# A change to a kernel

A Trainium2 kernel in Tile. Each change is traced through the code before it is run; then its result is given, and at the end why.

## The inputs

From the reference program:

~~~python
kernel_name = 'mk_perceiver_d2_seqx_r4_5ff850'
~~~

The reference program's inputs, by name, type and shape:

~~~text
x: float32 [64, 32, 256]
ctx_1024: float32 [64, 257, 256]
mask_BxSxS2_ik1: int32 [64, 32, 257]
L0_xattn_wq: float32 [256, 256]
L0_xattn_wk: float32 [256, 256]
L0_xattn_wv: float32 [256, 256]
L0_xattn_w_out: float32 [256, 256]
L0_attn_W1: float32 [256, 1536]
L0_attn_b1: float32 [1536]
L0_attn_W2: float32 [512, 256]
L0_attn_b2: float32 [256]
L0_attn_init_h: float32 [512]
L0_ffn_Wg: float32 [256, 8]
L0_ffn_W1: float32 [8, 256, 1024]
L0_ffn_b1: float32 [8, 1024]
L0_ffn_W2: float32 [8, 1024, 256]
L0_ffn_b2: float32 [8, 256]
L0_ffn_Ws1: float32 [256, 1024]
L0_ffn_bs1: float32 [1024]
L0_ffn_Ws2: float32 [1024, 256]
L0_ffn_bs2: float32 [256]
L1_xattn_wq: float32 [256, 256]
L1_xattn_bq: float32 [256]
L1_xattn_wk: float32 [256, 256]
L1_xattn_bk: float32 [256]
L1_xattn_wv: float32 [256, 256]
L1_xattn_bv: float32 [256]
L1_attn_Wq: float32 [256, 256]
L1_attn_bq: float32 [256]
L1_attn_Wk: float32 [256, 256]
L1_attn_bk: float32 [256]
L1_attn_Wv: float32 [256, 256]
L1_attn_bv: float32 [256]
L1_ffn_gate_w: float32 [16, 256]
L1_ffn_gate_bias: float32 [16]
L1_ffn_w1: float32 [16, 192, 256]
L1_ffn_w2: float32 [16, 256, 192]
L1_ffn_w3: float32 [16, 192, 256]
L1_ffn_ws1: float32 [192, 256]
L1_ffn_ws2: float32 [256, 192]
L1_ffn_ws3: float32 [192, 256]
~~~

## The kernel

This version passes the check below. Parts that the changes do not touch are left out, as marked.

~~~python
from contextlib import ExitStack
from types import SimpleNamespace
import numpy as np
import concourse.bass as bass
import concourse.tile as tile
from concourse import mybir
F32 = mybir.dt.float32
F32R = mybir.dt.float32r
I32 = mybir.dt.int32
U32 = mybir.dt.uint32
AF = mybir.ActivationFunctionType
ALU = mybir.AluOpType
AX = mybir.AxisListType
P = 128
B, S, D, KEYS = 64, 32, 256, 257
T = B * S
NT = T // P
NB = T // 512
KP = 258
EPS = 1e-5
NONE = 4096
ROUND = 1.5 * 2 ** 23
LN2 = 0.693359375, -2.12194440e-4
def f(ap):
    return ap.bitcast(F32)
# ... lines 26 to 48 left out
COFF, CARR = _consts()
def _kt(w):
    k, n = w.shape
    return np.ascontiguousarray(w.reshape(k // P, P, n).transpose(1, 0, 2))
def layouts(i):
# ... lines 54 to 70 left out
    def ffn1(u1, u3, u2):
        u1, u3, u2 = u1.T, u3.T, u2.T
        up = _kt(np.concatenate([u1[:, :P], u3[:, :P], u1[:, P:], u3[:, P:]], 1))
        dn = np.zeros((P, 2, D), np.float32)
        dn[:, 0] = u2[:P]
        dn[64:, 1] = u2[P:]
        return np.concatenate([up.reshape(P, 768), dn.reshape(P, 512)], 1)
# ... lines 78 to 84 left out
    def ffn0(a, c):
        return np.stack([_kt(a).reshape(P, 2, 1024)[:, 0], _kt(a).reshape(P, 2, 1024)[:, 1],
                         _kt(c).reshape(P, 2, 1024)[:, 0], _kt(c).reshape(P, 2, 1024)[:, 1]], 0)
# ... lines 88 to 90 left out
    o["m0_b2"] = i["L0_ffn_b2"]
    o["m0_sw"] = ffn0(ws1, ws2)
    o["m0_sb1"] = np.ascontiguousarray(i["L0_ffn_bs1"].reshape(8, P).T)
    o["m0_sb2"] = i["L0_ffn_bs2"].reshape(1, D)
    o["gru_w1"] = _kt(i["L0_attn_W1"])
# ... lines 96 to 100 left out
def split(k, pool, src, shape, tag, eng_l=None, bufs=None):
    nc = k.nc
    h = pool.tile(shape, F32R, name=tag + "H", tag=tag + "H", bufs=bufs)
    l = pool.tile(shape, F32R, name=tag + "L", tag=tag + "L", bufs=bufs)
    nc.scalar.copy(h, src)
    (eng_l or nc.vector).tensor_tensor(l, src, f(h), ALU.subtract)
    return h, l
def mm3(nc, out, chunks):
    n = len(chunks)
    for c, (lh, ll, rh, rl) in enumerate(chunks):
        nc.tensor.matmul(out, lhsT=ll, rhs=rh, start=(c == 0), stop=False)
        nc.tensor.matmul(out, lhsT=lh, rhs=rl, start=False, stop=False)
        last = nc.tensor.matmul(out, lhsT=lh, rhs=rh, start=False, stop=(c == n - 1))
    return last
def consts(k, pool, first, last):
    lo, hi = COFF[first][0], sum(COFF[last])
    c = pool.tile([P, hi - lo], F32, name="c_" + first)
    k.nc.sync.dma_start(out=c, in_=k.a["consts"][:, lo:hi])
    for n, (o, w) in COFF.items():
        if lo <= o < hi:
            setattr(k, n, c[:, o - lo:o - lo + w])
def setup(tc, ctx, a):
    nc = tc.nc
    k = SimpleNamespace(nc=nc, tc=tc, a=a)
    k.cp = ctx.enter_context(tc.tile_pool(name="const", bufs=1))
    k.ps = ctx.enter_context(tc.tile_pool(name="ps", bufs=1, space=bass.MemoryType.PSUM))
    k.tags, k.banks = {}, {"mm": [7]}
    k.dram = ctx.enter_context(tc.tile_pool(name="dram", bufs=1, space=bass.MemoryType.DRAM))
    k.xp = ctx.enter_context(tc.tile_pool(name="xp", bufs=1))
    k.xnp = ctx.enter_context(tc.tile_pool(name="xnp", bufs=1))
    k.lnp = ctx.enter_context(tc.tile_pool(name="lnp", bufs=3))
    consts(k, k.cp, "ident", "b4")
    k.nhalf = k.cp.tile([P, 1], F32, name="nhalf")
# ... lines 134 to 136 left out
    for t in range(NT):
        k.x.append(k.xp.tile([P, D], F32, name=f"x{t}"))
# ... lines 139 to 143 left out
def load_x(k, n):
    for t in range(k.loaded, n):
        k.nc.sync.dma_start(out=k.x[t], in_=k.a["x"][bass.ts(t, P), :])
    k.loaded = max(n, k.loaded)
def after(k, later, earlier):
    k.tc.add_manual_dep(
        later.ins, earlier.ins.name,
        mybir.DependencyInfo(mybir.DependencyClass.NoSync, mybir.DependencyReason.DATA), reason="order")
def table(k, number):
    load = k.nc.scalar.add_instruction(mybir.InstLoadActFuncSet(
        name=k.nc.get_next_instruction_name(), engine=mybir.EngineType.Activation, act_func_set_id=number))
    for i in k.group[1:] if k.group else ():
        after(k, load, i)
    k.group = [load]
def act(k, *args, **kw):
    i = k.nc.scalar.activation(*args, **kw)
    after(k, i, k.group[0])
    k.group.append(i)
EXPLN, SIGMOID, SILU = 6, 2, 18
def begin(k, tags):
    k.banks, at = {}, 0
    for tag, n in dict([*tags.values(), ("mm", 8 - sum(dict(tags.values()).values()))]).items():
        k.banks[tag] = list(range(at, at + n))
        at += n
    k.tags = {name: tag for name, (tag, _) in tags.items()}
    k.xnT, k.nxt = k.nxt, {}
def psum(k, name):
    turn = k.banks[k.tags.get(name, "mm")]
    turn.append(turn.pop(0))
    return k.ps.tile([P, 512], F32, name=name, tag=f"bank{turn[-1]}")
def layernorm(k, tiles, mult=None, places=None):
# ... lines 175 to 177 left out
    mv = k.lnp.tile([P, n, 2], F32, name=f"ln_mv{n}")
    for i, t in enumerate(tiles):
        st = k.lnp.tile([P, 6], F32, name="ln_st")
        nc.vector.bn_stats(st, k.x[t])
        nc.vector.bn_aggr(mv[:, i, :], st)
    ve = k.lnp.tile([P, n], F32, name=f"ln_ve{n}")
    rs = k.lnp.tile([P, n], F32, name=f"ln_rs{n}")
    nc.vector.tensor_scalar(ve, mv[:, :, 1], EPS, None, ALU.add)
    if k.newton:
        ln = k.lnp.tile([P, n], F32, name=f"ln_ln{n}")
# ... lines 188 to 192 left out
        nc.vector.tensor_tensor(rs, rs, ve, ALU.mult)
    else:
        k.pow = nc.gpsimd.tensor_tensor(rs, ve, k.nhalf.to_broadcast([P, n]), ALU.pow)
    if mult is not None:
        rs2 = k.lnp.tile([P, 1], F32, name="ln_rs2")
# ... lines 198 to 200 left out
    for i, t in enumerate(tiles):
        xn = (places[i] if places else k.lnp.tile([P, D + 5], F32, name="ln_xn", bufs=4))[:, :D]
        nc.vector.tensor_scalar(xn, k.x[t], mv[:, i, 0:1], rs[:, i:i + 1], ALU.subtract, ALU.mult)
        out.append(xn)
    return out
def ln_T(k, tiles, mult=None, into=None, slots=(0, 1, 2, 3), places=None):
    into = k.nxt if into is None else into
    nc = k.nc
    tiles = [tiles] if isinstance(tiles, int) else tiles
    xns = layernorm(k, tiles, mult, places)
    for t, xn in zip(tiles, xns):
        tb, ti = divmod(t, 4)
        if ti == 0:
            pool = k.xnp if slots[tb] < 4 else k.xnp4
            into[tb] = tuple(pool.tile([P, 2, 512], F32R, name=f"xn{v}{slots[tb]}") for v in "HL")
        h, l = into[tb]
# ... lines 217 to 221 left out
def xattn0(k, tail=None, meanwhile=None):
    nc, tc, a = k.nc, k.tc, k.a
    with ExitStack() as es:
        begin(k, {"pk": ("A", 2), "pv": ("A", 2), "psc": ("B", 2), "ptp": ("C", 2), "pav": ("D", 1)})
        wp = es.enter_context(tc.tile_pool(name="x0w", bufs=1))
        pp = es.enter_context(tc.tile_pool(name="x0", bufs=3))
        vlast = wp.tile([P, B, 2], F32, name="vlast")
        ncl = wp.tile([P, 2, B], F32, name="nclT")
        def last_values(wv):
            cl = wp.tile([P, 2, B], F32, name="clT")
            nc.scalar.dma_start(out=cl, in_=a["clastT"])
            nc.gpsimd.tensor_scalar(ncl, cl, -1.0, None, ALU.mult)
            pv = psum(k, "pvl")[:, :2 * B].rearrange("p (e b) -> p e b", e=2)
            for e in range(2):
                for d in range(2):
                    nc.tensor.matmul(pv[:, e, :], lhsT=wv[:, d, bass.ts(e, P)], rhs=cl[:, d, :],
                                     start=(d == 0), stop=(d == 1))
            nc.vector.tensor_copy(vlast, pv.rearrange("p e b -> p b e"))
        w = []
        for j in (1, 2, 0, 3):
            raw = wp.tile([P, 2, D], F32, name="w_x0", bufs=2)
            nc.scalar.dma_start(out=raw, in_=a["w_x0"][:, j])
            w.append((raw, split(k, wp, raw, [P, 2, D], f"w_x0_{j}", nc.vector)))
            if j == 2:
                last_values(raw)
        (kH, kL), (vH, vL), (qH, qL), (oH, oL) = [v for _, v in w]
        mdram = k.dram.tile([T, KEYS], F32, name="mdram")
        def prep(t):
            mi = pp.tile([P, KEYS], I32, name="mi", bufs=1)
            nc.sync.dma_start(out=mi, in_=a["mask"][bass.ts(t, P), :])
            eq = pp.tile([P, KEYS], F32, name="meq", bufs=2)
            nc.vector.tensor_scalar(eq, mi, 1.0, None, ALU.is_equal)
            keep = pp.tile([P, 1], F32, name="keep")
# ... lines 255 to 261 left out
        def qproj(tb):
            h, l = k.xnT[tb]
            Q = (pp.tile([P, 2, 512], F32R, name="QH", bufs=2), pp.tile([P, 2, 512], F32R, name="QL", bufs=2))
            for e in range(2):
                es_ = bass.ts(e, P)
                ps = psum(k, "pq")
                mm3(nc, ps, [(qH[:, d, es_], qL[:, d, es_], h[:, d, :], l[:, d, :]) for d in range(2)])
                nc.scalar.mul(Q[0][:, e, :], ps, -0.25)
                nc.vector.scalar_tensor_tensor(Q[1][:, e, :], ps, -0.25, f(Q[0][:, e, :]), ALU.mult, ALU.subtract)
            return Q
        def project(b, Q):
            ct = pp.tile([P, 2, KP], F32, name="ct", bufs=2)
            k.ct = nc.sync.dma_start(out=ct, in_=a["ctxT"][b])
            if b % 4 == 0:
                mbt[b // 4] = pp.tile([P, 4, KEYS], F32, name="mb", bufs=2)
# ... lines 277 to 280 left out
            cH = pp.tile([P, 2, KP], F32R, name="cxH", bufs=2)
            cL = pp.tile([P, 2, KP], F32R, name="cxL", bufs=2)
            for d in range(2):
                nc.scalar.activation(cH[:, d, :], ct[:, d, :], AF.Identity, bias=ncl[:, d, b:b + 1])
                if d == 0:
                    nc.vector.scalar_tensor_tensor(cL[:, d, :], ct[:, d, :], ncl[:, d, b:b + 1], f(cH[:, d, :]),
                                                   ALU.add, ALU.subtract)
                else:
                    nc.gpsimd.tensor_scalar(ct[:, d, :], ct[:, d, :], ncl[:, d, b:b + 1], None, ALU.add)
                    nc.gpsimd.tensor_tensor(cL[:, d, :], ct[:, d, :], f(cH[:, d, :]), ALU.subtract)
            kT = (pp.tile([P, 2, KP], F32R, name="KH", bufs=3), pp.tile([P, 2, KP], F32R, name="KL", bufs=3))
# ... lines 292 to 297 left out
            v = pp.tile([P, 2, D], F32, name="V", bufs=4)
# ... lines 299 to 305 left out
            for part, nm in zip(Q, ("qbH", "qbL")):
                qt = pp.tile([P, 2, 8, S], F32R, name=nm, bufs=2)
                nc.gpsimd.tensor_tensor(
                    qt, f(part[:, :, qs]).unsqueeze(2).to_broadcast([P, 2, 8, S]),
                    k.hm.unsqueeze(1).unsqueeze(3).to_broadcast([P, 2, 8, S]), ALU.mult)
                qb.append(qt)
            return mb, kT, v, qb
        def score(mb, kT, qb):
            sm = pp.tile([P, 4, KEYS], F32, name="sm", bufs=3)
            pr = sm
            nm = pp.tile([P, 4], F32, name="nmax")
            su = pp.tile([P, 4], F32, name="ssum")
# ... lines 318 to 328 left out
            rs = pp.tile([P, 4], F32, name="rsum")
# ... lines 330 to 333 left out
        def weigh(b, pr, v, av):
            bi = b % 4
            pT = pp.tile([P, 2, 512], F32, name="pT", bufs=1)
            for kt in range(2):
# ... lines 338 to 340 left out
                if kt == 0:
                    nc.scalar.copy(pT[:, kt, :], ps)
                else:
                    nc.vector.tensor_copy(pT[:, kt, :], ps)
            for p in range(8):
# ... lines 346 to 349 left out
        def finish(t, av):
            av4 = av.rearrange("p b j (r q) -> p (b j) r q", r=2)
            o = pp.tile([P, 8, S], F32, name="oT", bufs=1)
            nc.vector.tensor_scalar(o, av4[:, :, 0, :], k.pm[:, 0:1], None, ALU.mult)
            nc.vector.scalar_tensor_tensor(o, av4[:, :, 1, :], k.pm[:, 1:2], o, ALU.mult, ALU.add)
            vl = vlast[:, bass.ts(t, 4), :].rearrange("p b j -> p (b j)")
            nc.gpsimd.tensor_tensor(o, o, vl.unsqueeze(2).to_broadcast([P, 8, S]), ALU.add)
            o = o.rearrange("p (b j) q -> p j b q", j=2)
            h = pp.tile([P, 2, 4, S], F32R, name="ooH", bufs=1)
            l = pp.tile([P, 2, 4, S], F32R, name="ooL", bufs=1)
            nc.scalar.copy(h, o)
            nc.vector.tensor_tensor(l, o, f(h), ALU.subtract)
            h, l = (v.rearrange("p j b q -> p j (b q)") for v in (h, l))
            ps = psum(k, "po")[:, :D]
            mm3(nc, ps, [(h[:, j, :], l[:, j, :], oH[:, j, :], oL[:, j, :]) for j in range(2)])
            nc.vector.tensor_tensor(k.x[t], k.x[t], ps, ALU.add)
            if tail:
                tail(t)
        st, av, Q, mbt = {}, {}, {}, {}
        FIRST, STEP, QAT = 2, 3, 14
# ... lines 370 to 397 left out
def gru_weights(k, wp):
    nc, a = k.nc, k.a
    w = SimpleNamespace(up=[], down=[])
    src = a["gru_w1"].rearrange("p d (m n) -> p d m n", n=P)
    for g in range(3):
        for d in range(2):
            raw = wp.tile([P, 4, P], F32, name="gwraw", bufs=2)
            nc.sync.dma_start(out=raw, in_=src[:, d, 4 * g:4 * g + 4, :])
            h, l = (wp.tile([P, 4, P], F32R, name=f"gw1_{g}{d}{v}") for v in "HL")
            nc.scalar.mul(h, raw, -1.0 if g else 1.0)
            if g:
                nc.vector.scalar_tensor_tensor(l, raw, -1.0, f(h), ALU.mult, ALU.subtract)
            else:
                nc.gpsimd.tensor_tensor(l, raw, f(h), ALU.subtract)
            w.up.append((h, l))
    for i in range(2):
        raw = wp.tile([P, 4, P], F32, name="gwraw", bufs=2).rearrange("p m n -> p (m n)").rearrange("p (j n) -> p j n", j=2)
        nc.sync.dma_start(out=raw, in_=a["gru_w2"][:, 2 * i:2 * i + 2, :])
        w.down.append(split(k, wp, raw, [P, 2, D], f"gw2_{i}", nc.gpsimd))
    w.b1 = wp.tile([P, 12], F32, name="gb1")
    nc.sync.dma_start(out=w.b1, in_=a["gru_b1"])
    w.b2 = wp.tile([P, D], F32, name="gb2")
    nc.sync.dma_start(out=w.b2, in_=a["gru_b2"].partition_broadcast(P))
    w.h0 = wp.tile([P, 4], F32, name="gh0")
    nc.sync.dma_start(out=w.h0, in_=a["gru_h0"])
    w.nb1 = wp.tile([P, 12], F32, name="gnb1")
    nc.vector.tensor_scalar(w.nb1, w.b1, -1.0, None, ALU.mult)
    w.hb1 = wp.tile([P, 4], F32, name="ghb1")
    nc.vector.tensor_scalar(w.hb1, w.b1[:, 0:4], 0.5, None, ALU.add)
    return w
def gru(k, w, tail=None):
    nc, tc, a = k.nc, k.tc, k.a
    with ExitStack() as es:
        begin(k, {"pf": ("A", 2), "pi": ("B", 2), "ph": ("C", 1), "py": ("D", 1), "plog": ("R", 1), "prank": ("R", 1)})
        pp = es.enter_context(tc.tile_pool(name="g", bufs=2))
        g0 = pp.tile([P, 4], F32, name="gg0", bufs=1)
        z = {}
        def proj(tb, m, name):
            h, l = k.xnT[tb]
            ps = psum(k, name)
            mm3(nc, ps, [(w.up[m // 4 * 2 + d][0][:, m % 4, :], w.up[m // 4 * 2 + d][1][:, m % 4, :], h[:, d, :], l[:, d, :])
                         for d in range(2)])
            return ps
        def gates(tb):
            for t in range(4 * tb, 4 * tb + 4):
                nc.gpsimd.tensor_tensor(k.x[t], k.x[t], w.b2, ALU.add)
            for j in range(4):
                ab = pp.tile([P, 2, 512], F32, name="gab")
# ... lines 446 to 450 left out
                ln = pp.tile([P, 2, 512], F32, name="gln")
# ... lines 452 to 455 left out
                z[tb, j] = pp.tile([P, 512], F32, name="gz", bufs=9)
                nc.gpsimd.tensor_tensor(z[tb, j], ln[:, 0, :], ln[:, 1, :], ALU.subtract)
        def recur(tb):
            hs = []
            for j in range(4):
                ph = proj(tb, j, "ph")
                av = pp.tile([P, 512], F32, name="ga")
                bv = pp.tile([P, 512], F32, name="gb")
                g = pp.tile([P, 512], F32, name="gg")
                zt = z.pop((tb, j))
                act(k, av, zt, AF.Sigmoid, scale=-1.0)
                act(k, bv, zt, AF.Sigmoid)
                act(k, g, ph, AF.Sigmoid, bias=w.b1[:, j:j + 1])
                nc.vector.scalar_tensor_tensor(g, ph, w.hb1[:, j:j + 1], g, ALU.add, ALU.max)
                nc.gpsimd.tensor_tensor(g, g, bv, ALU.mult)
# ... lines 471 to 474 left out
                h = pp.tile([P, 512], F32, name="gh")
                nc.vector.tensor_tensor_scan(h, av, g, 0.0, ALU.mult, ALU.add)
                hs.append(split(k, pp, h, [P, 512], "ghs", bufs=6))
            for ti in range(4):
                t = 4 * tb + ti
# ... lines 480 to 488 left out
        g0s = pp.tile([P, 4], F32, name="g0s", bufs=1)
        g0h = pp.tile([P, 4], F32, name="g0h", bufs=1)
# ... lines 491 to 500 left out
def width(K):
    return D + 2 * K + 1
def most(K, E):
    return K * T // 256 + E - 1
def clear(k, pool):
    k.slots = {E: k.dram.tile([most(K, E) * 256, width(K)], F32, name=f"slots{E}") for K, E in ((2, 8), (4, 16))}
    zero = pool.tile([P, width(4)], F32, name="r_zero")
    k.nc.gpsimd.memset(zero, 0.0)
    for to in k.slots.values():
        w = 2 * to.shape[1]
        to = to.rearrange("(p n) w -> p (n w)", p=P)
        for i in range(to.shape[1] // w):
            yield
            dma = k.nc.sync.dma_start(out=to[:, bass.ts(i, w)].rearrange("p (n w) -> p n w", n=2),
                                      in_=zero[:, :w // 2].unsqueeze(1).to_broadcast([P, 2, w // 2]))
            after(k, dma, k.ct)
class Router:
    def __init__(self, k, pool, K, E, gate):
        nc = k.nc
        self.k, self.pool, self.K, self.E, self.slots = k, pool, K, E, k.slots[E]
        self.W, self.NBLK = width(K), most(K, E)
        consts(k, pool, "before", "last")
        wg = pool.tile([P, 2, E], F32, name="r_g")
        nc.sync.dma_start(out=wg, in_=gate)
        self.g = split(k, pool, wg, [P, 2, E], "r_g")
        self.ex, self.first, self.off = (pool.tile([P, E], F32, name=f"r_{v}0") for v in ("ex", "first", "off"))
        self.total = pool.tile([P, 1], F32, name="r_total0")
        for v in (self.ex, self.first, self.off, self.total):
            nc.gpsimd.memset(v, 0.0)
        self.num = pool.tile([P, NT], I32, name="r_num")
        nc.vector.tensor_scalar(self.num, k.tok1, float(NONE - 1), None, ALU.add)
        self.past = pool.tile([P, NT, E], F32, name="r_past")
        nc.gpsimd.memset(self.past, 0.0)
        self.queue, self.done = [], []
    def send(self, n=None):
        for pos, row in self.queue[:n]:
            i = self.k.nc.gpsimd.indirect_dma_start(
                out=self.slots, out_offset=bass.IndirectOffsetOnAxis(ap=pos, axis=0), in_=row, in_offset=None)
            if not self.k.newton:
                after(self.k, i, self.k.pow)
            for o in self.done:
                self.k.tc.declare_no_dep(i.ins, o.ins, reason="every choice writes a place of its own")
            self.done.append(i)
        self.queue = self.queue[n:] if n else []
    def t(self, name, shape, dt=F32, bufs=2):
        return self.pool.tile(shape, dt, name="r_" + name, bufs=bufs)
# ... lines 547 to 562 left out
    def rows(self, n):
        if self.W == D + 5:
            self.row = [self.k.lnp.tile([P, self.W], F32, name="ln_xn", bufs=4) for _ in range(n)]
        else:
            self.row = [self.t("row", [P, self.W], bufs=6) for _ in range(n)]
        return self.row
    def logits(self, xT, tiles):
        nc = self.k.nc
        h, l = xT
        gH, gL = self.g
        ps = psum(self.k, "plog")[:, :len(tiles) * self.E].rearrange("p (t e) -> p t e", e=self.E)
        for i, t in enumerate(tiles):
            ts = bass.ts(t, P)
            self.asked = mm3(nc, ps[:, i, :], [(h[:, d, ts], l[:, d, ts], gH[:, d, :], gL[:, d, :]) for d in range(2)])
        return ps
    def place(self, g, val):
# ... lines 579 to 589 left out
        io = k.iota[:, :E].unsqueeze(1).to_broadcast([P, n * K, E])
        nc.vector.tensor_tensor(oh.rearrange("p k t e -> p (k t) e"),
                                xf.rearrange("p k t -> p (k t)").unsqueeze(2).to_broadcast([P, n * K, E]), io, ALU.is_equal)
        asg = self.t("asg", [P, n, E])
        nc.vector.tensor_reduce(asg, oh.rearrange("p k t e -> p t e k"), AX.X, ALU.add)
        for t in range(n):
            nc.gpsimd.tensor_copy(row[t][:, D + K:D + 2 * K], xf[:, :, t])
            nc.gpsimd.tensor_copy(row[t].bitcast(I32)[:, D + 2 * K:], self.num[:, g + t:g + t + 1])
        pr = psum(k, "prank")[:, :(n + 1) * E].rearrange("p (t e) -> p t e", e=E)
        nc.tensor.matmul(pr, lhsT=k.ident, rhs=self.ex.unsqueeze(1).to_broadcast([P, n + 1, E]), start=True, stop=False)
        nc.tensor.matmul(pr[:, 0:n], lhsT=k.before, rhs=asg, start=False, stop=False)
        for t in range(n):
            nc.tensor.matmul(pr[:, t + 1:], lhsT=k.ones, rhs=asg[:, t:t + 1, :].to_broadcast([P, n - t, E]),
                             start=False, stop=(t == n - 1))
        nb8 = self.t("nb8", [P, E, 8])
        nc.vector.tensor_tensor(nb8, pr[:, n, :].unsqueeze(2).to_broadcast([P, E, 8]),
                                k.mult.unsqueeze(1).to_broadcast([P, E, 8]), ALU.is_gt)
        first = self.t("first", [P, E])
        nc.vector.tensor_reduce(first, nb8, AX.X, ALU.add)
        new = self.t("new", [P, E])
        nc.vector.tensor_tensor(new, first, self.first, ALU.subtract)
        end = self.t("end", [P, E])
        nc.vector.tensor_tensor_scan(end, k.ones[:, :E], new, self.total, ALU.mult, ALU.add)
        off = self.t("off", [P, E])
        nc.vector.tensor_tensor(off, end, first, ALU.subtract)
        less = self.t("less", [P, E])
        nc.vector.tensor_tensor(less, self.off, off, ALU.subtract)
        flat = "p t e -> p (t e)"
        wide = lambda v: v.unsqueeze(1).to_broadcast([P, n, E])
        slot = self.t("slot", [P, n, E])
        nc.vector.scalar_tensor_tensor(slot, pr[:, 0:n], 1.0 / 256, wide(self.first), ALU.mult, ALU.is_lt)
        nc.vector.tensor_tensor(slot, slot, wide(less), ALU.mult)
        nc.vector.tensor_tensor(slot, slot, wide(off), ALU.add)
        nc.vector.scalar_tensor_tensor(slot, slot, 256.0, pr[:, 0:n], ALU.mult, ALU.add)
        pick = self.t("pick", [P, K, n, E])
        nc.vector.tensor_tensor(pick.rearrange("p k t e -> p k (t e)"), oh.rearrange("p k t e -> p k (t e)"),
                                slot.rearrange(flat).unsqueeze(1).to_broadcast([P, K, n * E]), ALU.mult)
        posf = self.t("posf", [P, K, n])
        nc.vector.tensor_reduce(posf, pick, AX.X, ALU.add)
        pos = self.t("pos", [P, K, n], I32)
        self.placed = nc.vector.tensor_copy(pos, posf)
        self.ex = self.t("ex", [P, E])
        nc.vector.tensor_copy(self.ex, pr[:, n])
        nc.vector.tensor_scalar(self.past[:, g // n, :], end, k.part, None, ALU.is_le)
        nc.vector.scalar_tensor_tensor(new, new, 1.0, less, ALU.min, ALU.mult)
        self.off2 = self.t("off2", [P, E])
        nc.vector.tensor_tensor(self.off2, self.off, new, ALU.subtract)
        self.first, self.off, self.total = first, self.off2, end[:, E - 1:E]
        if g == 0:
            self.early = self.experts(1)
        self.queue += [(pos[:, j, t:t + 1], row[t]) for t in range(n) for j in range(K)]
        return oh, mx
    def finish(self):
        k, E, N = self.k, self.E, self.NBLK
        nc = k.nc
        self.send()
        self.eb = self.experts(NT)
        self.used = self.t("used", [1, 1], I32, 1)
        nc.vector.tensor_copy(self.used, self.total[0:1])
        ebf = self.t("ebf", [P, 1], bufs=1)
        nc.vector.tensor_copy(ebf, self.eb)
        dg = self.t("ebd", [P, N], bufs=1)
        nc.vector.tensor_scalar(dg, k.ident[:, :N], ebf, None, ALU.mult)
        ps = psum(k, "prank")[:, :N]
        nc.tensor.matmul(ps, lhsT=k.ones, rhs=dg, start=True, stop=True)
        self.expert = self.t("expert", [P, N], bufs=1)
        self.known = nc.vector.tensor_copy(self.expert, ps)
    def experts(self, steps):
        nc = self.k.nc
        sm = self.t("ebs", [P, 1])
        nc.vector.tensor_reduce(sm, self.past[:, :steps, :].rearrange("p s e -> p (s e)"), AX.X, ALU.add)
        eb = self.t("eb", [P, 1], I32)
        nc.vector.tensor_copy(eb, sm)
        nc.vector.tensor_scalar(eb, eb, self.E - 1, None, ALU.bitwise_and)
        return eb
    def expert_of(self, blk):
        eb = self.early if blk < self.K else self.eb
        return self.k.nc.values_load(eb[blk:blk + 1, 0:1], engines=[mybir.EngineType.SP], min_val=0, max_val=self.E - 1)
    def rest(self, blk, make):
        used = self.k.nc.values_load(self.used[0:1, 0:1], min_val=0, max_val=self.NBLK)
        with self.k.tc.If(used > blk):
            make()
class Rows:
    def __init__(self, k, pool, r, *sums):
        self.k, self.pool, self.r, self.sums = k, pool, r, sums
    def load(self, u, blk):
        u.row = self.pool.tile([P, 2, self.r.W], F32, name="xg", bufs=3)
        self.k.nc.sync.dma_start(out=u.row, in_=self.r.slots[bass.ts(blk, 256), :].rearrange("(s p) w -> p s w", s=2))
    def turn(self, u, blk):
        k, r, K = self.k, self.r, self.r.K
        nc = k.nc
        pt = psum(k, "pxt").rearrange("p (d n) -> p d n", d=2)
        for s in range(2):
            for d in range(2):
                nc.tensor.transpose(pt[:, d, bass.ts(s, P)], u.row[:, s, bass.ts(d, P)], k.ident)
        u.x = split(k, self.pool, pt, [P, 2, 256], "xg")
        w = self.pool.tile([P, 2, K], F32, name="xgw", bufs=2)
        nc.vector.scalar_tensor_tensor(w, u.row[:, :, D + K:D + 2 * K], r.expert[:, blk:blk + 1], u.row[:, :, D:D + K],
                                       ALU.is_equal, ALU.mult)
        u.share = self.pool.tile([P, 2], F32, name="share", bufs=4)
        nc.vector.tensor_reduce(u.share, w, AX.X, ALU.add)
        u.to = self.pool.tile([P, 2], I32, name="to", bufs=5)
        nc.vector.tensor_scalar(u.to, u.row.bitcast(I32)[:, :, D + 2 * K], NONE, None, ALU.bitwise_xor)
    def add(self, u, blk, y):
        both = [self.k.nc.gpsimd.indirect_dma_start(
            out=self.sums[blk % len(self.sums)], out_offset=bass.IndirectOffsetOnAxis(ap=u.to[:, s:s + 1], axis=0),
            in_=y[:, s, :], in_offset=None, bounds_check=T - 1, oob_is_err=False, compute_op=ALU.add) for s in range(2)]
        self.k.tc.declare_no_dep(both[1].ins, both[0].ins, reason="an expert's slots hold different tokens")
class Lazy:
    def __init__(self, *makers):
        self.makers, self.made = makers, {}
    def __getitem__(self, i):
        if i not in self.made:
            self.made[i] = self.makers[i]()
        return self.made[i]
def moe0_router(k, pool):
    return Router(k, pool, 2, 8, k.a["m0_g"])
def moe0_route(k, r, g, n):
    nc = k.nc
    E, K = r.E, r.K
    lg = r.t("lg", [P, n, E + K])
    nc.vector.tensor_copy(lg[:, :, :E], r.logits(k.nxt[g // 4], range(g % 4, g % 4 + n)))
    _, mx = r.place(g, lg[:, :, :E])
    nc.vector.tensor_tensor(lg[:, :, E:], mx[:, :, :K], mx[:, :, 0:1].to_broadcast([P, n, K]), ALU.subtract)
    nc.vector.tensor_tensor(lg[:, :, :E], lg[:, :, :E], mx[:, :, 0:1].to_broadcast([P, n, E]), ALU.subtract)
    lg = r.exp(lg.rearrange("p t e -> p (t e)")).rearrange("p (t e) -> p t e", t=n)
    sm = r.t("sm", [P, n])
    nc.vector.tensor_reduce(sm, lg[:, :, :E], AX.X, ALU.add)
    nc.vector.reciprocal(sm, sm)
    top = r.t("top", [P, n, K])
    nc.vector.tensor_tensor(top, lg[:, :, E:], sm.unsqueeze(2).to_broadcast([P, n, K]), ALU.mult)
    nc.vector.tensor_tensor(sm, top[:, :, 0], top[:, :, 1], ALU.add)
    nc.vector.tensor_scalar(sm, sm, 1e-9, None, ALU.add)
    nc.vector.reciprocal(sm, sm)
    for t in range(n):
        nc.vector.tensor_scalar(r.row[t][:, D:D + K], top[:, t, :], sm[:, t:t + 1], None, ALU.mult)
def moe0(k, r, tail):
    nc, tc, a = k.nc, k.tc, k.a
    E, K, NBLK = r.E, r.K, r.NBLK
    with ExitStack() as es:
        begin(k, {"pxt": ("A", 1), "ph": ("B", 4), "py": ("C", 2)})
        wp = es.enter_context(tc.tile_pool(name="m0k", bufs=1))
        pp = es.enter_context(tc.tile_pool(name="m0", bufs=2))
        sums = k.dram.tile([T, D], F32, name="sums")
        rows = Rows(k, pp, r, sums)
        sb2 = wp.tile([P, D], F32, name="m0sb2")
        nc.sync.dma_start(out=sb2, in_=a["m0_sb2"].partition_broadcast(P))
        nc.vector.tensor_scalar(sb2, sb2, 0.1, None, ALU.mult)
        r.finish()
        table(k, SILU)
        def load(src, b1src, b2src=None):
            raw = []
            for c in range(4):
                w = pp.tile([P, 1024], F32, name="wraw", bufs=4)
                nc.sync.dma_start(out=w, in_=src(c))
                raw.append(w)
            b1 = pp.tile([P, 8], F32, name="b1", bufs=4)
            nc.sync.dma_start(out=b1, in_=b1src)
            b2 = None
            if b2src is not None:
                b2 = pp.tile([P, D], F32, name="b2", bufs=4)
                nc.sync.dma_start(out=b2, in_=b2src)
            hl = Lazy(*[lambda c=c: split(k, pp, raw[c], [P, 1024], "w", nc.gpsimd if c == 3 else nc.vector, 6)
                        for c in range(4)])
            return hl, b1, b2
        def up(u, fp):
            xH, xL = u.x
            hl, b1, _ = u.w
            ph = psum(k, "ph").rearrange("p (f n) -> p f n", f=2)
            hf = pp.tile([P, 2, 256], F32, name="hf")
            for q in range(2):
                f_ = 2 * fp + q
                mm3(nc, ph[:, q, :], [(hl[d][0][:, bass.ts(f_, P)], hl[d][1][:, bass.ts(f_, P)], xH[:, d, :], xL[:, d, :])
                                      for d in range(2)])
                act(k, hf[:, q, :], ph[:, q, :], AF.Silu, bias=b1[:, f_:f_ + 1])
            u.h.append(split(k, pp, hf, [P, 2, 256], "hs", bufs=8))
        def down(u, s):
            hl = u.w[0]
            if s == 0:
                u.y = psum(k, "py").rearrange("p (s d) -> p s d", s=2)
            ss = bass.ts(s, P)
            mm3(nc, u.y[:, s, :], [(u.h[f_ // 2][0][:, f_ % 2, ss], u.h[f_ // 2][1][:, f_ % 2, ss],
                                    hl[2 + f_ // 4][0][:, bass.ts(f_ % 4, D)], hl[2 + f_ // 4][1][:, bass.ts(f_ % 4, D)])
                                   for f_ in range(8)])
        def shared(u0, u1):
            w = []
            def start(u, n):
                if n == u0:
                    w.append(load(lambda c: a["m0_sw"][c], a["m0_sb1"]))
                u.w = w[0]
                h, l = k.xnT[n // 2]
                u.x = tuple(v[:, :, bass.ts(n % 2, 256)] for v in (h, l))
            def end(u, n):
                for s in range(2):
                    t = 2 * n + s
                    nc.vector.scalar_tensor_tensor(k.x[t], u.y[:, s, :], 0.1, k.x[t], ALU.mult, ALU.add)
                    if t < EARLY:
                        save(t)
            return [(n, start, lambda u, n: None, end) for n in range(u0, u1)]
        def experts(first, limit):
            def start(u, blk):
                e = r.expert_of(blk)
                es_ = bass.ds(e, 1)
                u.w = load(lambda c: a["m0_w"][es_, c].rearrange("e p n -> p (e n)"),
                           a["m0_b1"][es_].rearrange("e p n -> p (e n)"),
                           a["m0_b2"][es_].rearrange("e n -> (e n)").partition_broadcast(P))
                rows.load(u, blk)
            def end(u, blk):
                y = pp.tile([P, 2, D], F32, name="y")
                nc.vector.tensor_tensor(y, u.y, u.w[2].unsqueeze(1).to_broadcast([P, 2, D]), ALU.add)
                for s in range(2):
                    nc.gpsimd.tensor_scalar(y[:, s, :], y[:, s, :], u.share[:, s:s + 1], None, ALU.mult)
                rows.add(u, blk, y)
            return [(blk, start, rows.turn, end) for blk in range(first, limit)]
        def run(jobs):
            units = []
            def begin_unit(i):
                u = SimpleNamespace(h=[])
                units.append(u)
                jobs[i][1](u, jobs[i][0])
            begin_unit(0)
            for i in range(len(jobs) + 1):
                cur = units[i] if i < len(jobs) else None
                if i == 0:
                    jobs[0][2](cur, jobs[0][0])
                if i + 1 < len(jobs):
                    begin_unit(i + 1)
                if cur:
                    for fp in range(2):
                        up(cur, fp)
                        cur.w[0][2 + fp]
                if i:
                    prev = units[i - 1]
                    down(prev, 0)
                    down(prev, 1)
                    jobs[i - 1][3](prev, jobs[i - 1][0])
                if cur:
                    for fp in range(2, 4):
                        up(cur, fp)
                        if i + 1 < len(jobs):
                            units[i + 1].w[0][fp - 2]
                            if fp == 2:
                                jobs[i + 1][2](units[i + 1], jobs[i + 1][0])
        EARLY = 8
        def save(t):
            nc.sync.dma_start(out=sums[bass.ts(t, P), :], in_=k.x[t])
        for t in range(NT):
            nc.gpsimd.tensor_tensor(k.x[t], k.x[t], sb2, ALU.add)
        for t in range(EARLY, NT):
            save(t)
        run(shared(0, EARLY // 2) + experts(0, 19))
        r.rest(19, lambda: (run(experts(19, 20)), r.rest(20, lambda: run(experts(20, NBLK)))))
        for t in range(NT):
            nc.sync.dma_start(out=k.x[t], in_=sums[bass.ts(t, P), :])
        for t in range(EARLY):
            tail(t)
        run(shared(EARLY // 2, 8))
        for t in range(EARLY, NT):
            tail(t)
def attentions1(k, tail):
    nc, tc, a = k.nc, k.tc, k.a
    with ExitStack() as es:
        begin(k, {**{'pq': ('A', 2), 'psc': ('B', 1), 'ptp': ('C', 1), 'pav': ('D', 1), 'po': ('E', 1), 'pv': ('E', 1), 'plog': ('R', 1), 'prank': ('R', 1)}})
        mid = {}
        k.newton = True
        wp = es.enter_context(tc.tile_pool(name="l1w", bufs=1))
        pp = es.enter_context(tc.tile_pool(name="l1", bufs=2))
        table(k, EXPLN)
        def weights(name):
            w = wp.tile([P, 3, 2, D], F32, name="l1w")
            nc.sync.dma_start(out=w, in_=a[name + "_w"])
            b = wp.tile([P, 2, 2], F32, name=name + "b")
            nc.sync.dma_start(out=b, in_=a[name + "_b"])
            bv = wp.tile([P, D], F32, name=name + "bv")
            nc.sync.dma_start(out=bv, in_=a[name + "_bv"].partition_broadcast(P))
            return [split(k, wp, w[:, j], [P, 2, D], f"{name}w{j}") for j in range(3)], b, bv
        ((qH, qL), (kH, kL), (vH, vL)), xb, xbv = weights("x1")
        bk16 = wp.tile([P, 2], F32, name="x1bk")
        nc.vector.tensor_scalar(bk16, xb[:, 1, :], -1.0 / 16.0, None, ALU.mult)
        def queries(tb):
            h, l = k.xnT[tb]
            q = pp.tile([P, 2, 512], F32, name="q", bufs=1)
            for e in range(2):
                es_ = bass.ts(e, P)
                ps = psum(k, "pq")
                mm3(nc, ps, [(qH[:, d, es_], qL[:, d, es_], h[:, d, :], l[:, d, :]) for d in range(2)])
                nc.scalar.activation(q[:, e, :], ps, AF.Identity, bias=xb[:, 0, e:e + 1])
            gH, gL = split(k, pp, q, [P, 2, 512], "qs", bufs=1)
            c = pp.tile([P, 4], F32, name="qbk")
            ps = psum(k, "pq")[:, 0:4]
            for ti in range(4):
                for e in range(2):
                    nc.tensor.matmul(ps[:, ti:ti + 1], lhsT=q[:, e, bass.ts(ti, P)], rhs=bk16[:, e:e + 1],
                                     start=(e == 0), stop=(e == 1))
            nc.vector.tensor_copy(c, ps)
            qk = pp.tile([P, 2, 512], F32, name="qk")
            for d in range(2):
                ds_ = bass.ts(d, P)
                ps = psum(k, "pq")
                mm3(nc, ps, [(kH[:, e, ds_], kL[:, e, ds_], gH[:, e, :], gL[:, e, :]) for e in range(2)])
                nc.scalar.mul(qk[:, d, :], ps, -1.0 / 16.0)
            cl = pp.tile([4, 4, D], F32, name="x1cl")
            nc.sync.dma_start(out=cl, in_=a["clast"][:, bass.ts(tb, 4), :])
            return qk, c, cl
        def softmax(ps, bias, n):
            sc = pp.tile([P, n], F32, name=f"sc{n}")
            mn, su, rs = (pp.tile([P, 1], F32, name=f"s{v}{n}") for v in ("mn", "su", "rs"))
            nc.vector.tensor_tensor_reduce(out=sc, in0=ps, in1=bias, scale=1.0, scalar=3.0e38,
                                           op0=ALU.add, op1=ALU.min, accum_out=mn)
            act(k, sc, sc, AF.Exp, bias=mn, scale=-1.0, accum_out=su)
            nc.vector.reciprocal(rs, su)
            return sc, rs
        def xscore(t, qk, c, cl):
            ct, cn = [], []
            for hf in range(2):
                v = pp.tile([P, 2, 2, KP], F32, name="ct1", bufs=5)
                nc.sync.dma_start(out=v, in_=a["ctxT"][bass.ts(2 * t + hf, 2)].rearrange("b p d n -> p b d n"))
                ct.append(v)
            for hf in range(2):
                v = pp.tile([P, 2, 2, D], F32, name="cn1", bufs=5)
                nc.sync.dma_start(out=v, in_=a["ctxN"][t][:, bass.ts(hf, 2)])
                cn.append(v)
            ps = psum(k, "psc")[:, :KEYS]
            for d in range(2):
                for b in range(4):
                    nc.tensor.matmul(ps[bass.ts(b, S), :], lhsT=qk[:, d, bass.ds((t % 4) * P + b * S, S)],
                                     rhs=ct[b // 2][:, b % 2, d, :KEYS], start=(d == 0), stop=(d == 1))
            pr, rs = softmax(ps, c[:, t % 4:t % 4 + 1].to_broadcast([P, KEYS]), KEYS)
            return cn, pr, rs, cl
        def xweigh(t, cn, pr, rs, cl):
            pl = pp.tile([P, 4], F32, name="pl1")
            nc.vector.tensor_scalar(pl, k.b4, pr[:, KEYS - 1:KEYS], None, ALU.mult)
            ps = psum(k, "ptp")
            for kt in range(2):
                nc.tensor.transpose(ps[:, bass.ts(kt, P)], pr[:, bass.ts(kt, P)], k.ident)
            nc.tensor.transpose(ps[:4, 2 * P:3 * P], pl, k.ident)
            pT = pp.tile([P, 2, P], F32, name="pT1")
            nc.scalar.copy(pT, ps[:, :2 * P].rearrange("p (k n) -> p k n", k=2))
            plT = pp.tile([4, P], F32, name="plT1")
            nc.scalar.copy(plT, ps[:4, 2 * P:3 * P])
            av = psum(k, "pav")[:, :D]
            nc.tensor.matmul(av, lhsT=plT, rhs=cl[:, t % 4, :], start=True, stop=False)
            for kt in range(2):
                for b in range(4):
                    nc.tensor.matmul(av[bass.ts(b, S), :], lhsT=pT[:, kt, bass.ts(b, S)], rhs=cn[b // 2][:, b % 2, kt, :],
                                     start=False, stop=(kt == 1))
            o = pp.tile([P, D], F32, name="o1")
            nc.scalar.mul(o, av, rs)
            ps = psum(k, "ptp")[:, :D].rearrange("p (d n) -> p d n", d=2)
            for d in range(2):
                nc.tensor.transpose(ps[:, d, :], o[:, bass.ts(d, P)], k.ident)
            oH, oL = split(k, pp, ps, [P, 2, P], "os1")
            nc.gpsimd.tensor_tensor(k.x[t], k.x[t], xbv, ALU.add)
            ps = psum(k, "po")[:, :D]
            mm3(nc, ps, [(oH[:, d, :], oL[:, d, :], vH[:, d, :], vL[:, d, :]) for d in range(2)])
            nc.vector.tensor_tensor(k.x[t], k.x[t], ps, ALU.add)
            ln_T(k, t, into=mid, slots=(4, 0, 2, 0))
        def project(t):
            h, l = (v[:, :, bass.ds(t % 4 * P, 256)] for v in mid[t // 4])
            qk = pp.tile([P, 2, 2, 256], F32, name="qk1")
            for n in range(2):
                wH, wL = sw[n]
                for e in range(2):
                    es_ = bass.ts(e, P)
                    ps = psum(k, "pq")[:, :256]
                    mm3(nc, ps, [(wH[:, d, es_], wL[:, d, es_], h[:, d, :], l[:, d, :]) for d in range(2)])
                    nc.scalar.activation(qk[:, n, e, :], ps, AF.Identity, bias=(bq16 if n == 0 else sb[:, 1])[:, e:e + 1],
                                         scale=-1.0 / 16.0 if n == 0 else 1.0)
            return qk
        def sscore(t, qk):
            h, l = mid[t // 4]
            ts = bass.ts(t % 4, P)
            qs = bass.ts(t % 2, P)
            wH, wL = sw[2]
            pv = psum(k, "pv")[:, :D]
            mm3(nc, pv, [(h[:, d, ts], l[:, d, ts], wH[:, d, :], wL[:, d, :]) for d in range(2)])
            v = pp.tile([P, D], F32, name="v1")
            nc.scalar.copy(v, pv)
            ps = psum(k, "psc")[:, :P]
            for e in range(2):
                nc.tensor.matmul(ps, lhsT=qk[:, 0, e, qs], rhs=qk[:, 1, e, qs], start=(e == 0), stop=(e == 1))
            return v, *softmax(ps, k.causal, P)
        def sweigh(t, v, pr, rs):
            ps = psum(k, "ptp")[:, :P]
            nc.tensor.transpose(ps, pr, k.ident)
            pT = pp.tile([P, P], F32, name="pa1")
            nc.scalar.copy(pT, ps)
            av = psum(k, "pav")[:, :D]
            nc.tensor.matmul(av, lhsT=pT, rhs=v, start=True, stop=True)
            nc.gpsimd.tensor_tensor(k.x[t], k.x[t], sbv, ALU.add)
            nc.vector.scalar_tensor_tensor(k.x[t], av, rs, k.x[t], ALU.mult, ALU.add)
            tail(t)
        cross, own = {}, {}
        LAG = 4
        for i in range(NT + LAG + 1):
            if i < NT:
                if i == 0:
                    q = queries(0)
                if i % 4 == 0 and i:
                    q = qn
                cross[i] = xscore(i, *q)
                if i % 4 == 1 and i + 4 < NT:
                    qn = queries(i // 4 + 1)
            if i == 0:
                sw, sb, sbv = weights("a1")
                consts(k, wp, "causal", "causal")
                bq16 = wp.tile([P, 2], F32, name="a1bq")
# ... lines 997 to 1006 left out
def moe1_router(k, pool):
    r = Router(k, pool, 4, 16, k.a["m1_g"])
    r.gb = pool.tile([P, 16], F32, name="r_gb")
    k.nc.sync.dma_start(out=r.gb, in_=k.a["m1_gb"].partition_broadcast(P))
    return r
def moe1_route(k, r, g, n):
    nc = k.nc
    E, K, G = r.E, r.K, 4
# ... lines 1015 to 1058 left out
def moe1(k, r, out):
    nc, tc, a = k.nc, k.tc, k.a
    E, K, NBLK = r.E, r.K, r.NBLK
    with ExitStack() as es:
        EARLY = 8
        begin(k, {"plog": ("A", 2), "prank": ("A", 2), "pxt": ("A", 2), "ph": ("B", 4), "py": ("C", 2)})
        pp = es.enter_context(tc.tile_pool(name="m1", bufs=2))
        sums = k.dram.tile([T, D], F32, name="sums1")
# ... lines 1067 to 1070 left out
        def load(src):
            raw = pp.tile([P, 1280], F32, name="w1raw", bufs=4)
            nc.sync.dma_start(out=raw, in_=src)
            def half(lo, hi, nm):
                h, l = split(k, pp, raw[:, lo:hi], [P, hi - lo], "w1" + nm, bufs=3)
                return [v.rearrange("p (d n) -> p d n", d=2) for v in (h, l)]
            return Lazy(lambda: half(0, 768, "u"), lambda: half(768, 1280, "d"))
        def up(u):
            xH, xL = u.x
# ... lines 1080 to 1085 left out
            hf = pp.tile([P, 2, 256], F32, name="hf1", bufs=3)
# ... lines 1087 to 1090 left out
            hH = pp.tile([P, 2, 256], F32R, name="h1H", bufs=3)
            hL = pp.tile([P, 2, 256], F32R, name="h1L", bufs=3)
# ... lines 1093 to 1096 left out
        def down(u):
            hH, hL = u.h
            dH, dL = u.w[1]
            u.y = psum(k, "py").rearrange("p (s d) -> p s d", s=2)
            for s in range(2):
                ss = bass.ts(s, P)
                mm3(nc, u.y[:, s, :], [(hH[q, i, ss], hL[q, i, ss], dH[q, i, :], dL[q, i, :])
                                       for i, q in ((0, slice(0, P)), (1, slice(64, P)))])
        def shared(first, last):
            w = []
            def start(u, n):
                if n == first:
                    w.append(load(a["m1_sw"]))
                u.w = w[0]
                h, l = k.xnT[n // 2]
                u.x = tuple(v[:, :, bass.ts(n % 2, 256)] for v in (h, l))
            def end(u, n):
                y = pp.tile([P, 2, D], F32, name="y1", bufs=4)
                nc.scalar.copy(y, u.y)
                nc.sync.dma_start(out=sums[bass.ts(n, 256), :].rearrange("(s p) d -> p s d", s=2), in_=y)
            return [(n, start, lambda u, n: None, end) for n in range(first, last)]
        def experts(first, limit):
            def start(u, blk):
                if blk == 0:
                    with tc.high_priority():
                        r.finish()
                e = r.expert_of(blk)
                u.w = load(a["m1_w"][bass.ds(e, 1)].rearrange("e p n -> p (e n)"))
                rows.load(u, blk)
            def end(u, blk):
                y = pp.tile([P, 2, D], F32, name="y1", bufs=4)
                for s in range(2):
                    nc.scalar.mul(y[:, s, :], u.y[:, s, :], u.share[:, s:s + 1])
                rows.add(u, blk, y)
            return [(blk, start, rows.turn, end) for blk in range(first, limit)]
        def run(jobs):
            n = len(jobs)
            units = {}
            for i in range(n + 2):
                if i < n:
                    units[i] = SimpleNamespace()
                    jobs[i][1](units[i], jobs[i][0])
                if 1 <= i <= n:
                    u = units[i - 1]
                    jobs[i - 1][2](u, jobs[i - 1][0])
                    if n > USUAL:
                        with tc.issue_after((r.known if i > EARLY else turned).ins):
                            u.w[0], u.w[1]
                        with tc.issue_after(r.placed.ins), tc.issue_after(r.asked.ins):
                            up(u)
                    else:
                        u.w[0], u.w[1]
                        up(u)
                if i >= 2:
                    u = units.pop(i - 2)
                    down(u)
                    jobs[i - 2][3](u, jobs[i - 2][0])
        USUAL = 40
        run(shared(0, 8) + experts(0, USUAL))
        r.rest(40, lambda: (run(experts(40, 42)), r.rest(42, lambda: run(experts(42, NBLK)))))
        nc.gpsimd.dma_start(out=out, in_=sums, accum_op=ALU.add, max_dma_last_dim=2048)
AFTER_X0 = (1, 0, 2, 3)
def tail0(k, r, t):
    ln_T(k, [t, t + 1], slots=AFTER_X0, places=r.rows(2))
    r.send()
    moe0_route(k, r, t, 2)
def tail1(k, r, t, out):
    k.nc.sync.dma_start(out=out[bass.ts(t, P), :], in_=k.x[t])
    if t % 2 == 0:
        r.places = r.rows(2)
    ln_T(k, t, slots=(1, 3, 4, 2), places=[r.places[t % 2]])
    r.send(r.K)
    if t % 2 == 1:
        moe1_route(k, r, t - 1, 2)
def body(tc, a, out):
    with ExitStack() as es:
        k = setup(tc, es, a)
        with tc.tile_pool(name="m0r", bufs=1) as pool:
# ... lines 1175 to 1177 left out
            with tc.tile_pool(name="gw", bufs=1) as gp:
                w = []
                def meanwhile(i):
                    if i == 36:
                        w.append(gru_weights(k, gp))
                    if 4 <= i:
                        next(zeros, None)
                        if i % 4 == 0:
                            next(zeros, None)
                xattn0(k, lambda t: ln_T(k, t, slots=AFTER_X0), meanwhile)
                gru(k, w[0], lambda t: tail0(k, r, t))
            moe0(k, r, lambda t: ln_T(k, t))
        with tc.tile_pool(name="xnp4", bufs=1) as k.xnp4, tc.tile_pool(name="m1r", bufs=1) as pool:
            r = moe1_router(k, pool)
            attentions1(k, lambda t: tail1(k, r, t, out))
            moe1(k, r, out)
def kernel(**inputs):
    import concourse.bacc as bacc
    from concourse.bass_utils import run_bass_kernel_spmd
    arrays = {n + "_dram": np.ascontiguousarray(v) for n, v in layouts({n: np.asarray(v) for n, v in inputs.items()}).items()}
    nc = bacc.Bacc("TRN2", target_bir_lowering=False, num_devices=1)
    a = {n.removesuffix("_dram"): nc.dram_tensor(n, v.shape, mybir.dt.from_np(v.dtype), kind="ExternalInput").ap()
         for n, v in arrays.items()}
    out = nc.dram_tensor("out_dram", (T, D), F32, kind="ExternalOutput").ap()
    with tile.TileContext(nc, schedule_with_timeline_sim=True) as tc:
        body(tc, a, out)
    r = run_bass_kernel_spmd(nc, [arrays], core_ids=[0])
    return r.results[0]["out_dram"].reshape(B, S, D)
~~~

## The check

Each version is built for the chip and then run in the instruction-level simulator with its race detector on. The run must end, and the outputs must be finite and agree with the reference within bounds. A version can fail by a data race, a semaphore race, a deadlock, NaN or inf, wrong values, a read of memory that it has not written, or a refusal by the build. The simulator fills memory that was never written with NaN and refuses most reads of bytes that still belong to an earlier tile. Tile gives a tile its slot at its first write; tiles of one tag take their slots in the order in which the code first writes them, while other ready work may be reordered; a deadlock over slots is found when the kernel is built.

## Change 1, to the kernel above

~~~diff
--- before.py
+++ after.py
@@ -737,10 +737,10 @@
         nc.vector.tensor_scalar(sb2, sb2, 0.1, None, ALU.mult)
         r.finish()
         table(k, SILU)
-        def load(src, b1src, b2src=None):
+        def load(src, b1src, b2src=None, name="wraw"):
             raw = []
             for c in range(4):
-                w = pp.tile([P, 1024], F32, name="wraw", bufs=4)
+                w = pp.tile([P, 1024], F32, name=name, bufs=4)
                 nc.sync.dma_start(out=w, in_=src(c))
                 raw.append(w)
             b1 = pp.tile([P, 8], F32, name="b1", bufs=4)
@@ -772,11 +772,9 @@
                                     hl[2 + f_ // 4][0][:, bass.ts(f_ % 4, D)], hl[2 + f_ // 4][1][:, bass.ts(f_ % 4, D)])
                                    for f_ in range(8)])
         def shared(u0, u1):
-            w = []
+            w = load(lambda c: a["m0_sw"][c], a["m0_sb1"], name="wraw" if u0 == 0 else "wlate")
             def start(u, n):
-                if n == u0:
-                    w.append(load(lambda c: a["m0_sw"][c], a["m0_sb1"]))
-                u.w = w[0]
+                u.w = w
                 h, l = k.xnT[n // 2]
                 u.x = tuple(v[:, :, bass.ts(n % 2, 256)] for v in (h, l))
             def end(u, n):
@@ -838,12 +836,13 @@
         for t in range(EARLY, NT):
             save(t)
         run(shared(0, EARLY // 2) + experts(0, 19))
+        late = shared(EARLY // 2, 8)
         r.rest(19, lambda: (run(experts(19, 20)), r.rest(20, lambda: run(experts(20, NBLK)))))
         for t in range(NT):
             nc.sync.dma_start(out=k.x[t], in_=sums[bass.ts(t, P), :])
         for t in range(EARLY):
             tail(t)
-        run(shared(EARLY // 2, 8))
+        run(late)
         for t in range(EARLY, NT):
             tail(t)
 def attentions1(k, tail):
~~~

### Trace

1. The diff, hunk by hunk.
 - Hunk 1: `load` gains `name="wraw"`. That name becomes the tile name and, by default, the tag of the four `[P, 1024]` F32 tiles (4 KiB per partition each, `bufs=4`).
 - Hunk 2: `shared` calls `load` when the job list is built instead of inside `start`. The tag is "wraw" for `u0 == 0` and "wlate" otherwise, and the `n == u0` branch is gone.
 - Hunk 3: `late = shared(EARLY // 2, 8)` stands before `r.rest(19, ...)`, and `run(late)` replaces the call after the first tails. Tags touched are "wlate" and "b1". No PSUM bank or index is named.

2. Do the calls bind? `load(lambda c: a["m0_sw"][c], a["m0_sb1"], name=...)` leaves `b2src=None`, so no b2 tile is made. The expert call passes three positional arguments and keeps "wraw". `u.w = w` gives the triple that `up` unpacks in `hl, b1, _ = u.w` and that `run` indexes in `cur.w[0][2 + fp]`. The old `w[0]` was the same triple. `EARLY` is assigned before either `shared` call. Closed.

3. Does the first load move? `shared(0, 4)` is evaluated before `experts(0, 19)`, which only builds a list. Then `run` calls `begin_unit(0)`. The old first `start` issued the same four wraw DMAs and the b1 DMA there, with nothing in between. Tag order stays shared, block 0, block 1, and so on.

4. Who writes wlate before its first read? The four `nc.sync.dma_start(out=w, in_=src(c))` run with c = 0..3 from `a["m0_sw"][c]`, an external input. Each fills all 128 x 1024 floats, 4 KiB per partition, as the wraw load does. The readers are the `Lazy` splits, made on first `__getitem__`.
 In `run(late)`, job 0 reaches `up(cur, 0)`, which asks for `hl[0]` and `hl[1]`; then `cur.w[0][2]` and `[3]` make the rest. All of this is after the Ifs in the code. The writes are outside and before them, so they happen whichever branch is taken. Tile records the write-to-read dependency through the tile.

5. Could the lazy splits be made inside an untaken If? Building `late` calls `load`, which only constructs `Lazy`; no index is taken. The `wH`/`wL` tiles (6 slots per tag) are therefore still first written in `run(late)`, after those of the expert blocks, as before. Late needs four of each and holds them for jobs 4..7. At that point all expert jobs have been emitted and their splits can be released. Closed.

6. Does the longer life of raw data block "wraw"? Had late used "wraw", its four tiles would have held all four slots across the Ifs, and block 19 could not load. The separate tag has four slots and exactly one set of four tiles, so its writes wait for no earlier wlate tile. Expert blocks 19..22 keep all four wraw slots.

7. "b1" is not renamed: can it deadlock? The late b1 is allocated after block 18's and is last read by the acts of job 7, after the Ifs. It holds one of four slots throughout. `NBLK` is 2*2048/256 + 7 = 23, so the inner blocks are 19, then 20, 21, 22.
 Block 19 runs alone: late plus one. In the nested run, i = 0 starts 20, then 21, so late plus two. After the four `up` calls of 20, i = 1 starts 22, so at most late plus three = 4, even if 20's b1 were not yet released.
 The fifth allocation from late (late, 19, 20, 21, 22) would collide only under strict rotation. Tile takes slots from a free pool, and 19's b1 is released by its own acts. No cycle follows. The first wait, that of late's b1, is for blocks already emitted. Closed by slot count and free-pool allocation.

8. Space: wlate adds 16 KiB, so the pools need a sum. Per-partition bytes in `m0`:
 - wraw 16384, wlate 16384, wH and wL 24576 each, hsH and hsL 16384 each: 114688.
 - b2 4096, hf 4096, y 4096, xgH and xgL 4096 each: 20480.
 - xg 3 x 2112 = 6336; b1, xgw, share and to about 480.
 This gives 141984. Adding m0sb2 1024, sixteen x tiles 16384, eight `xn` tiles 32768 and ln_xn 4 x 1056 = 4224 gives 196384.
 Left are the small lnp tiles (about 0.8 KB), the constants and `m0r`. The `m0r` pool has r_zero 1088 and r_past 512 plus many tiles of 32 to 256 bytes; the constants are a few 128-wide blocks. The widths in `_consts` and some router lines are left out; the visible uses suggest roughly 7 to 9 KB together.
 The total is near 206 KB, against the Trainium skill's SBUF size of about 208 KiB usable (212992 bytes). It appears to fit by several KB.

9. Is that limit plausible here, since `gw` and `x0` are gone? Both close before `moe0`: `gp` ends with its `with`, and xattn0 and gru use their own ExitStacks. `xnp4` opens after `moe0`. None counts in step 8.

10. Can the earlier DMAs race or starve? The late loads sit on the sync queue, as do the expert loads and saves. Their sources are never written. Their destination slots may reuse bytes of closed pools, which Tile orders by release. The Trainium skill's DMA page says queue order is not completion order; the reads rest on Tile's completion waits, not on the queue.

11. Is anything consumed by `late` stale? `start` still reads `k.xnT[n // 2]` and `end` still updates `k.x[t]` when `run(late)` is emitted. That is after `sums` has been reloaded into `k.x` and after the early tails. For t = 8..15, `if t < EARLY` is false, so no save happens. `table(k, SILU)` and the act group are untouched. The bias `b1[:, f_:f_ + 1]` comes from late's own b1, kept live through job 7. Values are the same as before.

12. Weighing. The riskiest new access is late's b1, held across the conditional expert runs with only four slots. It is closed by the at-most-four live count of step 7. Next is the extra 16 KiB, which step 8 fits with a margin of several KB, resting partly on unprinted widths. The forecast is a pass; the residual risks are a refusal for space, or a deadlock on "b1".

Verdict before the run: it passes the check (chance of passing: 82 in 100).

### Result

The version deadlocked.

~~~text
DeadlockException: Deadlock detected!
Tile b1_14869 (needed by I-14850, BassTileConditionalBlock from kernel.py::670) is waiting for a slot of tag 'b1' (without tag= or offset=, a tile's tag is its name) of pool 'm0' (bufs=4); only 1 of that tag's slots is held (by b1_14834), but this control-flow block can't start until as many are free as its body uses.
If the tiles on a line above must be live at the same time, raise bufs= for their tag or give some of them another tag.
  line 1201, in kernel: with tile.TileContext(nc, schedule_with_timeline_sim=True) as tc:
~~~

## Trying a fix

The message puts b1_14834 in one of the four slots of 'b1' in pool 'm0', while the conditional block I-14850 waits to start; b1_14869 is a tile that the block needs. Moving `late = shared(EARLY // 2, 8)` before `r.rest(19, ...)` loads the late b1 before the If, and its last reader is an `act` in `run(late)`, after the If. The outer body loads b1 for blocks 19, 20, 21 and 22, the last three in the nested If, since `NBLK` is 23. It therefore asks for four free slots up front, and only three can be free. Releases inside the body do not help it start. A repair must keep the late b1 off the slots the body uses. Deriving its name from `name`, as the raw tiles do, gives it another tag and leaves the experts all four.

~~~diff
--- before.py
+++ after.py
@@ -744,5 +744,5 @@
                 nc.sync.dma_start(out=w, in_=src(c))
                 raw.append(w)
-            b1 = pp.tile([P, 8], F32, name="b1", bufs=4)
+            b1 = pp.tile([P, 8], F32, name=name + "b1", bufs=4)
             nc.sync.dma_start(out=b1, in_=b1src)
             b2 = None
~~~

The experts keep tag "wrawb1" with four slots, which the body can have once earlier blocks finish; the late tile alone uses "wlateb1". No b2 is made for it, and its splits come after the Ifs, so no other tag of `load` is held across them. The new tag adds four times 32 bytes, 128 per partition. The main remaining risk is space, with "wlate" adding 16 KiB and some widths unprinted; a pass is likely. Chance of passing: 86 in 100.

The patched version passed the check.

The pass confirms that a separate b1 tag clears the deadlock and that the added space fits; the patched version was not run on a chip. It cures the fault, adds no order and keeps the early load, for 128 bytes per partition. The forecast's "no other tag of `load` is held across them" is false: "wlate" is held too, but the blocks inside use none of its slots. `bufs=5` on b1 would likely do as well.

## Why change 1 failed

Tile schedules an `If` as one unit, and the message gives the rule that follows for slots: the block starts only when as many are free as its whole body uses, nested blocks included. The late b1 tile cannot free its slot before the block: its readers need the late splits, and tiles of the tags `wH` and `wL` are first written in code order, so after those of the block.

Before the change, the second shared load came from `start` inside `run(shared(EARLY // 2, 8))`, after the Ifs, so no b1 tile was held across them.

On a chip. The build stops while the instructions are being ordered, so no program exists and nothing reaches a chip.

The trace in hindsight. Step 7 went wrong. It saw the late b1 tile held through the Ifs, counted "late plus three = 4", and closed on "Tile takes slots from a free pool, and 19's b1 is released by its own acts." It assumed, unchecked, that a conditional block may start with fewer slots free than its body uses, so that 19's slot could serve block 22. Its claim that the fifth allocation "would collide only under strict rotation" is therefore false.

The printed `with self.k.tc.If(used > blk): make()` wraps blocks 19 to 22, so the body's four b1 tiles should have been set against the three slots left. "No cycle follows" is false as well, and the reason that late's first wait is for blocks already emitted looks at the wrong wait.

Step 6 had seen the same danger for "wraw", yet the unrenamed b1 in the same `load` was waved through. Step 12 ranked b1 as the riskiest access and kept a deadlock as residual, but called it "closed by the at-most-four live count of step 7", which is false for the same reason, and forecast a pass. The space worry of step 8 did not come true: the patched version passes.

To carry over. When a load is moved ahead of a Tile `If` and its reader stays behind it, check every tag that the load writes: slots held across the block plus those its whole body uses, nested blocks included, must not exceed `bufs`.
